# A change to a kernel

A Trainium2 kernel in raw Bass. Each change is traced through the code before it is run; then its result is given, and at the end why.

## The inputs

From the reference program:

~~~python
kernel_name = 'mk_seq_postln_d1_jaxref_r4_c8ba6e'
~~~

The reference program's inputs, by name, type and shape:

~~~text
L0_attn_x: float32 [4, 1024, 512]
L0_attn_Wk: float32 [512, 512]
L0_attn_bk: float32 [512]
L0_attn_Wv: float32 [512, 512]
L0_attn_bv: float32 [512]
L0_attn_Wr: float32 [512, 512]
L0_attn_br: float32 [512]
L0_attn_Wo: float32 [512, 512]
L0_attn_bo: float32 [512]
L0_attn_tmk: float32 [1, 1, 512]
L0_attn_tmv: float32 [1, 1, 512]
L0_attn_tmr: float32 [1, 1, 512]
L0_attn_time_decay: float32 [512]
L0_attn_time_first: float32 [512]
L0_ffn_wg: float32 [512, 8]
L0_ffn_W: float32 [8, 512, 512]
L0_ffn_b: float32 [8, 512]
~~~

## The kernel

This version passes the check below. Parts that the changes do not touch are left out, as marked.

~~~python
from contextlib import ExitStack
import concourse.bass as bass
from concourse import mybir
ALU = mybir.AluOpType
ACT = mybir.ActivationFunctionType
AX_X = mybir.AxisListType.X
F32 = mybir.dt.float32
F32R = mybir.dt.float32r
I32 = mybir.dt.int32
U32 = mybir.dt.uint32
P = 128
BATCH, TIME, H = 4, 1024, 512
EXPERTS = 8
CH = H // P
TB = 512
HALVES = TIME // TB
BLOCKS = BATCH * HALVES
PAIRS = CH // 2
CHUNKS = BLOCKS * CH
TPB = TB // P
TOKENS = BATCH * TIME
TILES = TOKENS // P
SORTED = TILES + EXPERTS - 1
LISTS = SORTED + SORTED % 2
RING = 6
PART = 8
ID_RING = 2 * RING
AHEAD = 5
EPS = 1e-5
EXPONENT_CAP = 27.0
SIGMOID_CAP = 2.0 ** 80
LN_SHIFT = 60
LN2 = 0.6931471805599453
# ... lines 34 to 42 stand in the diff
        eng.wait_ge(sem, value)
class Block:
    def __init__(self, i, batch, half, prev=True, prev2=True, last=False):
        self.i, self.batch, self.half = i, batch, half
        self.prev, self.prev2, self.last = prev, prev2, last
# ... lines 48 to 55 left out
def build(nc, x, xT, w_square, w_experts, vectors, bo, b_experts, wg, out):
    x1_rows = nc.dram_tensor("x1_rows", [TOKENS + 1, H], F32, kind="Internal").ap()
    with ExitStack() as ctx:
        cursor = [0]
        def place(name, shape, dtype, at=None):
            size = 4
            for n in shape[1:]:
                size *= n
            size = (size + 31) // 32 * 32
            offset = cursor[0] if at is None else at
            if at is None:
# ... lines 67 to 81 stand in the diff
        xb = place("xb", [P, CH, TB + 1], F32)
        temps_at = cursor[0]
        ee = place("ee", [P, 2, 2, TB], F32)
# ... lines 85 to 88 left out
        state = place("state", [P, 2, 3, TB + 1], F32)
        cursor[0] = max(cursor[0], temps_at + 4 * 11 * 1024)
        rows_at = cursor[0]
# ... lines 92 to 98 stand in the diff
        wgs = place("wgs", [P, CH, EXPERTS], F32)
        wdec = place("wdec", [P, CH], F32)
        uw = place("uw", [P, CH], F32)
        nbr = place("nbr", [P, CH], F32)
        cap_u = place("cap_u", [P, CH], F32)
        start_state = place("start_state", [P, CH, 3], F32)
        carry = place("carry", [P, CH, 3], F32)
        bn = place("bn", [P, TPB, 6], F32)
        stats = place("stats", [P, TPB, 2], F32)
        rstd = place("rstd", [P, TPB], F32)
        nmr = place("nmr", [P, TPB], F32)
# ... lines 110 to 117 stand in the diff
        iota_q = place("iota_q", [P, P], F32)
# ... lines 119 to 125 left out
        assert cursor[0] <= nc.sbuf_usable_end, cursor[0]
# ... lines 127 to 154 stand in the diff
        work = place("work", [P, EXPERTS, TILES], F32)
# ... lines 156 to 164 left out
        starts = place("starts", [P, EXPERTS], F32)
        after = place("after", [P, SORTED, EXPERTS], F32)
        assert cursor[0] <= rows_at, (cursor[0], rows_at)
        cursor[0] = rows_at
        tile_e = place("tile_e", [P, SORTED], F32)
        tile_ei = place("tile_ei", [P, SORTED], I32)
        gates = place("gates", [P, SORTED], F32)
        empty = place("empty", [P, SORTED], F32)
        ids = place("ids", [P, SORTED], U32)
        id_now = place("id_now", [P, ID_RING, 1], U32)
        bn2 = place("bn2", [P, RING, 6], F32)
# ... lines 176 to 182 stand in the diff
        vb = ctx.enter_context(nc.psum_tensor("vb", [P, TB], F32))
        rb = ctx.enter_context(nc.psum_tensor("rb", [P, TB], F32))
        y_ps = ctx.enter_context(nc.psum_tensor("y_ps", [P, 2, H], F32))
        t_ps = ctx.enter_context(nc.psum_tensor("t_ps", [P, CH, P], F32))
        lg_ps = ctx.enter_context(nc.psum_tensor("lg_ps", [P, TILES, EXPERTS], F32))
        y_banks = [y_ps[:, 0, :], y_ps[:, 1, :], kb[:], rb[:]]
        turn_banks = [vb[:], eb[:], t_ps[:].rearrange("p c q -> p (c q)"), kb[:]]
        vb_turned = vb[:].rearrange("p (c q) -> p c q", c=CH)
        list_ps = lg_ps[:].rearrange("p t e -> p (t e)")[:, 0:3 * LISTS]
        turned_ps = [t_ps[:], kb[:].rearrange("p (c q) -> p c q", c=CH)]
        def sem(name):
            return ctx.enter_context(nc.semaphore(name))
        waits_passed = sem("waits_passed")
# ... lines 196 to 202 stand in the diff
        x_loaded, x_padded, diffed, mixed_f32 = sem("x_loaded"), sem("x_padded"), sem("diffed"), sem("mixed_f32")
        mixed_hi, mixed_lo = sem("mixed_hi"), sem("mixed_lo")
        k_filled, v_filled, r_filled = sem("k_filled"), sem("v_filled"), sem("r_filled")
# ... lines 206 to 216 left out
        row_stored = [sem(f"row_stored{j}") for j in range(TPB)]
        y_filled, y_taken, bn_done, stats_done = sem("y_filled"), sem("y_taken"), sem("bn_done"), sem("stats_done")
        row_turned, x1T_moved = sem("row_turned"), sem("x1T_moved")
        var_ln, rstd_ready, nmr_ready, x1_ready = sem("var_ln"), sem("rstd_ready"), sem("nmr_ready"), sem("x1_ready")
        logits_done = sem("logits_done")
        route_const, routed, hot_ready, shifted = sem("route_const"), sem("routed"), sem("hot_ready"), sem("shifted")
# ... lines 223 to 232 stand in the diff
        scattered = [sem(f"scattered{n}") for n in range(RING)]
        def wait_apart(eng, sem, value):
            if not isinstance(value, int) or value > 0:
# ... lines 236 to 246 stand in the diff
        x1_v = x1_rows[0:TOKENS, :].rearrange("(n p) h -> n p h", p=P)
        w_v = w_square.rearrange("m (c p) o -> m p c o", p=P)
        we_v = w_experts.rearrange("e (c p) o -> e p c o", p=P)
        out_v = out.rearrange("b t h -> (b t) h")
        @block.sync
        def _(sp):
# ... lines 253 to 257 left out
            def load_rows(n, tiles, first=False):
                for j in tiles:
                    if not first:
                        wait_apart(sp, row_turned, n * TPB + (j + 1 - TPB))
                        wait_apart(sp, row_stored[j], n * 16)
                    sp.dma_start(rows[:, j], x_v[n * TPB + j]).then_inc(row_loaded[j], 16)
            def store_rows(n, tiles):
# ... lines 265 to 273 stand in the diff
                    wait_apart(sp, mixed_f32, i * 6 + 6)
# ... lines 275 to 288 stand in the diff
            for hp in range(2):
                half = slice(2 * hp, 2 * hp + 2)
                sp.dma_start(xb[:, half, 1:], xT_v[0, :, half, 0:TB]).then_inc(x_first[hp], 16)
# ... lines 292 to 299 stand in the diff
            sp.dma_start(wgs[:], wg.rearrange("(c p) e -> p c e", p=P)).then_inc(wg_loaded, 16)
            sp.wait_ge(consts_set, 1)
            sp.dma_start(x1_rows[TOKENS:TOKENS + 1, :], zero_row[:]).then_inc(zero_stored, 16)
# ... lines 303 to 323 stand in the diff
                g = i * CH + c
                if m == K:
                    bank, filled = kb[:], k_filled
                    wait(pe, d_ready, g)
                elif m == V:
                    bank, filled = vb[:], v_filled
                    wait(pe, evn_ready, g)
                else:
                    bank, filled = rb[:], r_filled
# ... lines 333 to 336 left out
                if first and m != K:
                    pe.wait_ge(w_lo, m + 2)
                o = c * P
                k = 0
                for h in range(CH):
                    if first and m == K and h % 2 == 0:
# ... lines 343 to 349 stand in the diff
            def bias_out(bank):
                pe.matmul(bank, ones[:], bo2[:], start=True, stop=False)
            def project_out(n, half, j):
                pe.wait_ge(wkv_done, n * 2 + 2)
# ... lines 354 to 360 stand in the diff
                    mm = pe.matmul(y_ps[:, j % 2, :], rw[:, half, c, j * P:(j + 1) * P], w_o[:, c, :],
                                   start=False, stop=(c == CH - 1))
                mm.then_inc(y_filled, 1)
            def turn_rows(n, j, bank=t_ps):
                pe.wait_ge(x1_ready, n * TPB + (j + 1))
                for c in range(CH):
                    mm = pe.transpose(bank[:, c, :], rows[:, j, c * P:(c + 1) * P], ident[:])
# ... lines 368 to 452 left out
            logits_before(3)
# ... lines 454 to 460 stand in the diff
                if j + 1 < TPB:
                    turn_last(j + 1)
                pe.wait_ge(x1T_moved, last * TPB + (j + 1))
                for c in range(CH):
                    mm = pe.matmul(lg_ps[:, last * TPB + j, :], x1T_last[:, j, c, :], wgs[:, c, :], start=(c == 0), stop=(c == CH - 1))
# ... lines 466 to 472 left out
            for t in range(TILES):
# ... lines 474 to 476 left out
                mm = pe.matmul(list_ps, place_q[:, t, :], place_list[:, t].rearrange("p w k -> p (w k)"),
                               start=(t == 0), stop=(t == TILES - 1))
# ... lines 479 to 505 stand in the diff
                for n in range(RING):
# ... lines 507 to 512 left out
        @block.scalar
# ... lines 514 to 520 stand in the diff
                act.wait_ge(r_filled, g + 1)
                act.activation(rb[:], rb[:], ACT.Exp, bias=nbr[:, c:c + 1], scale=-1.0).then_inc(er_ready, 1)
# ... lines 523 to 576 left out
            def norm(n, h):
                act.wait_ge(nmr_ready, n * 2 + (h + 1))
                for j in range(2 * h, 2 * h + 2):
                    act.activation(rows[:, j], rows[:, j], ACT.Identity, bias=nmr[:, j:j + 1],
                                   scale=rstd[:, j:j + 1]).then_inc(x1_ready, 1)
# ... lines 582 to 591 stand in the diff
            def step(s):
                i, m, m2 = s.i, s.i - 1, s.i - 2
                after = (1 - s.half, s.batch + s.half)
# ... lines 595 to 623 left out
                if not s.last:
                    mix_hi(i + 1, K, 1)
# ... lines 626 to 634 stand in the diff
                    enter_q(0, *after)
# ... lines 636 to 641 left out
# ... lines 642 to 649 stand in the diff
                if not s.last:
                    if s.half == 0:
# ... lines 652 to 665 left out
# ... lines 666 to 685 stand in the diff
# ... lines 686 to 691 left out
            last = BLOCKS - 1
            move_turned(last - 1, 0)
# ... lines 694 to 712 stand in the diff
                act.activation(x1T_last[:, j], turn_banks[j].rearrange("p (c q) -> p c q", c=CH), ACT.Copy).then_inc(x1T_moved, 1)
            norm_last(0)
# ... lines 715 to 732 stand in the diff
                act.wait_ge(var2_ln, k + 1)
                act.activation(rstd2[:, n:n + 1], rstd2[:, n:n + 1], ACT.Exp, scale=-0.5).then_inc(rstd2_ready, 1)
# ... lines 735 to 759 stand in the diff
# ... lines 760 to 762 left out
                pool.tensor_tensor(ee[:, p, b, :], ee[:, p, b, :], state[:, b, SB, 0:TB], ALU.add).then_inc(den_added, 1)
                pool.wait_ge(a_scanned, g + 1)
                pool.tensor_tensor(evn[:, p, b, :], evn[:, p, b, :], state[:, b, SA, 0:TB], ALU.add).then_inc(num_added, 1)
            def step(s):
# ... lines 767 to 771 left out
# ... lines 772 to 792 stand in the diff
            rc.append(pool.iota(iota_q[:], pattern=[[1, P]], base=0, channel_multiplier=0, allow_small_or_imprecise_dtypes=True))
            rc.append(pool.iota(steps[:], pattern=[[0, EXPERTS], [P, TILES]], base=0, channel_multiplier=0, allow_small_or_imprecise_dtypes=True))
            rc.append(pool.iota(iota_k[:], pattern=[[1, LISTS]], base=0, channel_multiplier=0, allow_small_or_imprecise_dtypes=True))
# ... lines 796 to 819 stand in the diff
                part_shape = [P, PART, 2, LISTS]
# ... lines 821 to 827 stand in the diff
                pool.indirect_dma_start(
                    out=xg[:, m % RING, :], out_offset=None, in_=x1_rows[:, :],
                    in_offset=bass.IndirectOffsetOnAxis(ap=id_now[:, m, :], axis=0)).then_inc(gathered[m % RING], 16)
# ... lines 831 to 855 left out
        def _(dve):
            def difference(n, batch=None):
# ... lines 858 to 862 left out
                dve.tensor_tensor(diff[:], xb[:, :, 1:], xb[:, :, 0:TB], ALU.subtract).then_inc(diffed, 1)
            def mix_matrix(n, m, hp):
                if not (isinstance(n, int) and n == 0 and m == K):
# ... lines 866 to 872 stand in the diff
            def running_max(i, c):
                g = i * CH + c
                dve.wait_ge(k_filled, g + 1)
# ... lines 876 to 934 left out
            def add_rows(n, j, bank=None):
                dve.wait_ge(row_loaded[j], n * 16 + 16)
                dve.wait_ge(y_filled, n * TPB + (j + 1))
                dve.tensor_tensor(rows[:, j], rows[:, j], y_ps[:, j % 2, :] if bank is None else bank, ALU.add).then_inc(y_taken, 1)
# ... lines 939 to 943 left out
            def statistics(n, j):
                dve.wait_ge(y_taken, n * TPB + (j + 3))
                dve.bn_stats(bn[:, j, :], rows[:, j]).then_inc(bn_done, 1)
# ... lines 947 to 1027 left out
            cs = [dve.memset(zero_row[:], 0.0), dve.memset(start_state[:], 0.0),
# ... lines 1029 to 1052 stand in the diff
            for hp in range(2):
                half = slice(2 * hp, 2 * hp + 2)
                dve.wait_ge(x_first[hp], 16)
                dve.tensor_tensor(diff[:, half], xb[:, half, 1:], xb[:, half, 0:TB], ALU.subtract).then_inc(diffed, 1)
                dve.wait_ge(diffed, hp + 1)
# ... lines 1058 to 1065 stand in the diff
            dve.tensor_tensor(b_split[:, LO], b_raw[:], b_split[:, HI].bitcast(F32), ALU.subtract).then_inc(b_lo, 1)
            mix_matrix(0, V, 0)
            mix_matrix(0, V, 1)
            first_lo(V, 0)
# ... lines 1070 to 1076 stand in the diff
            walk(dve, step, dve.Fori)
            last = BLOCKS - 1
# ... lines 1079 to 1082 left out
            def shift_last(j):
                dve.wait_ge(rstd_ready, last * 2 + (j + 1))
# ... lines 1085 to 1097 stand in the diff
                ins.then_inc(routed, 1)
# ... lines 1099 to 1136 left out
            dve.tensor_tensor(place_k[:], over(dest_f[:, 0, :, None], [P, TILES, LISTS]),
                              over(iota_k[:, None, :], [P, TILES, LISTS]), ALU.is_equal).then_inc(tile_placed, 1)
            dve.wait_ge(tile_placed, 1)
            dve.tensor_tensor(place_list[:, :, 0, :], place_k[:], over(token1[:, :, None], [P, TILES, LISTS]), ALU.mult)
            for t in range(0, TILES, PART):
# ... lines 1142 to 1172 stand in the diff
                dve.bn_aggr(stats2[:, n, :], bn2[:, n, :]).then_inc(stats2_done, 1)
            def shift2(k, n):
# ... lines 1175 to 1199 stand in the diff
    from concourse.bass_utils import run_bass_kernel_spmd
# ... lines 1201 to 1220 left out
~~~

## The check

Each version is built for the chip and then run in the instruction-level simulator with its race detector on. The run must end, and the outputs must be finite and agree with the reference within bounds. A version can fail by a data race, a semaphore race, a deadlock, NaN or inf, wrong values, a read of memory that it has not written, or a refusal by the build. The simulator fills memory that was never written with NaN and refuses most reads of bytes that still belong to an earlier tile.

## Change 1, to the kernel above

~~~diff
--- before.py
+++ after.py
@@ -34,9 +34,7 @@
 START = -1e30
 K, V, R, O = range(4)
 HI, LO = range(2)
-EXPERT_ORDER = (0, 3, 1, 4, 2, 5, 6, 7)
 SQ, SA, SB = range(3)
-BIAS_ROWS = 2 * EXPERTS
 VEC_BK, VEC_BV, VEC_BR, VEC_MK, VEC_MV, VEC_MR, VEC_DECAY, VEC_FIRST = range(8)
 def wait(eng, sem, value):
     if not isinstance(value, int) or value > 0:
@@ -67,15 +65,20 @@
                 cursor[0] += size
             return nc.alloc_sbuf_tensor_at(name, shape, dtype, offset=offset)
         base = nc.sbuf_base + (-nc.sbuf_base) % 32
-        cursor[0] = base
-        mat = 2 * CH * H * 4
-        w_kvr = place("w_kvr", [P, 3, 2, CH, H], F32R)
-        mixed = place("mixed", [P, 3, 2, CH, TB], F32R)
+        half_mat = CH * H * 4
+        mat = 2 * half_mat
+        part_at = {("w", K): base, ("x", K): base + mat, ("x", V): base + 2 * mat, ("w", V): base + 3 * mat,
+                   ("w", R): base + 4 * mat, ("x", R): base + 5 * mat}
+        w_kvr = [place(f"w_kvr{m}", [P, 2, CH, H], F32R, at=part_at["w", m]) for m in (K, V, R)]
+        mixed = [place(f"mixed{m}", [P, 2, CH, TB], F32R, at=part_at["x", m]) for m in (K, V, R)]
+        unsplit = [place(f"unsplit{m}", [P, 2, CH, TB], F32, at=part_at["x", m]) for m in (K, V, R)]
+        w_e = place("w_e", [P, EXPERTS, CH, H], F32, at=base)
+        assert EXPERTS * half_mat == 4 * mat
+        cursor[0] = base + 6 * mat
+        rw = place("rw", [P, HALVES, CH, TB], F32)
         w_o = place("w_o", [P, CH, H], F32)
-        rw = place("rw", [P, HALVES, CH, TB], F32)
-        cursor[0] = base + 8 * mat
-        w_e_bytes = EXPERTS * mat
-        unsplit = place("unsplit", [P, 3, 2, CH, TB], F32, at=base + 3 * mat)
+        pad_at = cursor[0]
+        cursor[0] += 4 * 4 * H
         diff_at = cursor[0]
         diff = place("diff", [P, CH, TB], F32)
         xb_at = cursor[0]
@@ -92,7 +95,6 @@
         rows = place("rows", [P, TPB, H], F32)
         x1T_at = cursor[0]
         x1T = place("x1T", [P, CH, P], F32)
-        bias_rows = place("bias_rows", [P, H], F32R)
         bo2 = place("bo2", [P, H], F32R)
         ident = place("ident", [P, P], F32)
         vec = place("vec", [P, 8, CH], F32)
@@ -110,8 +112,6 @@
         eps_t = place("eps_t", [P, 1], F32)
         cap_t = place("cap_t", [P, 1], F32)
         cap27 = place("cap27", [P, 1], F32)
-        part = place("part", [P, 1], F32)
-        part8 = place("part8", [P, 1], F32)
         behind = place("behind", [P, P], F32R)
         ones = place("ones", [P, P], F32R)
         one_t = place("one_t", [P, 1], F32)
@@ -127,28 +127,21 @@
         filled = place("filled", [P, P], F32, at=x1T_at)
         w_raw = [place(f"w_raw{m}", [P, CH, H], F32, at=at)
                  for m, at in enumerate((temps_at, temps_at + 4 * 4 * TB, temps_at + 4 * 8 * TB))]
-        raw_at = base + 7 * mat
-        b_raw = place("b_raw", [EXPERTS + 1, H], F32, at=raw_at)
-        b_split = place("b_split", [EXPERTS + 1, 2, H], F32R, at=raw_at + 4 * H)
-        zero_row = place("zero_row", [1, H], F32, at=raw_at + 4 * 3 * H)
-        w_e = place("w_e", [P, EXPERTS, 2, CH, H], F32R, at=base)
-        assert w_e_bytes == diff_at - base
-        we_raw = [place(f"we_raw{n}", [P, CH, H], F32, at=at) for n, at in enumerate((diff_at, xb_at))]
-        xgT = place("xgT", [P, 3, 2, CH, P], F32R, at=diff_at)
-        assert 4 * 3 * 2 * CH * P <= temps_at - diff_at
+        b_raw = place("b_raw", [1, H], F32, at=pad_at)
+        b_split = place("b_split", [1, 2, H], F32R, at=pad_at + 4 * H)
+        zero_row = place("zero_row", [1, H], F32, at=pad_at + 4 * 3 * H)
+        rows_last = place("rows_last", [P, TPB, H], F32, at=diff_at)
+        b_all = place("b_all", [P, EXPERTS, H], F32, at=part_at["w", R])
+        cursor[0] = part_at["x", R]
+        xg = place("xg", [P, RING, H], F32)
+        yo = place("yo", [P, RING, H], F32)
+        xgT = place("xgT", [P, 3, CH, P], F32)
+        assert cursor[0] <= part_at["x", R] + 2 * mat
         x1T_last = place("x1T_last", [P, TPB, CH, P], F32, at=temps_at)
         cursor[0] = temps_at
         place_q = place("place_q", [P, TILES, P], F32R)
         place_k = place("place_k", [P, TILES, LISTS], F32)
-        xg_at = cursor[0]
         place_list = place("place_list", [P, TILES, 3, LISTS], F32R)
-        arrays_at = cursor[0]
-        cursor[0] = temps_at
-        yo = place("yo", [P, RING, H], F32)
-        assert cursor[0] <= xg_at
-        xg = place("xg", [P, RING, H], F32, at=xg_at)
-        assert xg_at + 4 * RING * H <= rows_at
-        cursor[0] = arrays_at
         lg = place("lg", [P, TILES, EXPERTS], F32)
         hot = place("hot", [P, EXPERTS, TILES], F32R)
         gate_e = place("gate_e", [P, TILES, EXPERTS], F32)
@@ -176,7 +169,6 @@
         stats2 = place("stats2", [P, RING, 2], F32)
         rstd2 = place("rstd2", [P, RING], F32)
         nmr2 = place("nmr2", [P, RING], F32)
-        sel_e = place("sel_e", [P, 3, P], F32R)
         assert cursor[0] <= rows_at + 4 * (TPB * H + CH * P), cursor[0] - rows_at
         kb = ctx.enter_context(nc.psum_tensor("kb", [P, TB], F32))
         eb = ctx.enter_context(nc.psum_tensor("eb", [P, TB], F32))
@@ -196,7 +188,7 @@
         vec_loaded, w_loaded = sem("vec_loaded"), {n: sem(f"w_loaded{n}") for n in (V, R, O)}
         x_first, w_k_loaded = [sem(f"x_first{n}") for n in range(2)], [sem(f"w_k_loaded{n}") for n in range(2)]
         bias_zero = sem("bias_zero")
-        b_loaded, wg_loaded, bias_moved, zero_stored = sem("b_loaded"), sem("wg_loaded"), sem("bias_moved"), sem("zero_stored")
+        wg_loaded, bias_moved, zero_stored = sem("wg_loaded"), sem("bias_moved"), sem("zero_stored")
         consts_set, decay_exp, vec_ready = sem("consts_set"), sem("decay_exp"), sem("vec_ready")
         w_hi, w_lo, b_hi, b_lo = sem("w_hi"), sem("w_lo"), sem("b_hi"), sem("b_lo")
         ident_zero, ident_ready, bo_loaded = sem("ident_zero"), sem("ident_ready"), sem("bo_loaded")
@@ -223,10 +215,9 @@
         tile_placed, gate_split, gate_placed = sem("tile_placed"), sem("gate_split"), sem("gate_placed")
         gate_exp, counted, placed, listed = sem("gate_exp"), sem("counted"), sem("placed"), sem("listed")
         ids_ready, tiles_ready = sem("ids_ready"), sem("tiles_ready")
-        we_loaded = [sem(f"we_loaded{n}") for n in range(2)]
-        we_hi, we_lo = sem("we_hi"), [sem(f"we_lo{n}") for n in range(2)]
+        we_loaded, biases_loaded, last_loaded = sem("we_loaded"), sem("biases_loaded"), sem("last_loaded")
         id_set, gathered = sem("id_set"), [sem(f"gathered{n}") for n in range(RING)]
-        turned, turned_hi, turned_lo, sel_set = sem("turned"), sem("turned_hi"), sem("turned_lo"), sem("sel_set")
+        turned, turned_moved, bias_added = sem("turned"), sem("turned_moved"), sem("bias_added")
         expert_filled, bn2_done, stats2_done = sem("expert_filled"), sem("bn2_done"), sem("stats2_done")
         var2_ln, rstd2_ready, nmr2_ready, out_ready = (
             sem("var2_ln"), sem("rstd2_ready"), sem("nmr2_ready"), sem("out_ready"))
@@ -236,11 +227,6 @@
                 eng.wait_ge(sem, value)
                 if not isinstance(value, int):
                     eng.sem_inc(waits_passed, 1)
-        def expert_lo(eng, q):
-            e = EXPERT_ORDER[q]
-            eng.wait_ge(we_hi, q + 1)
-            eng.tensor_tensor(w_e[:, e, LO], we_raw[q % 2][:], w_e[:, e, HI].bitcast(F32),
-                              ALU.subtract).then_inc(we_lo[q % 2], 1)
         block = ctx.enter_context(nc.Block())
         xT_v = xT.rearrange("b (c p) t -> b p c t", p=P)
         x_v = x.rearrange("b (n p) h -> (b n) p h", p=P)
@@ -265,9 +251,9 @@
                 for j in tiles:
                     wait_apart(sp, x1_ready, n * TPB + (j + 1))
                     sp.dma_start(x1_v[n * TPB + j], rows[:, j]).then_inc(row_stored[j], 16)
-            def load_expert(q):
-                wait(sp, we_lo[q % 2], q // 2)
-                sp.dma_start(we_raw[q % 2][:], we_v[EXPERT_ORDER[q]]).then_inc(we_loaded[q % 2], 16)
+            def load_experts(experts):
+                for e in experts:
+                    sp.dma_start(w_e[:, e], we_v[e]).then_inc(we_loaded, 16)
             def step(s):
                 i, m = s.i, s.i - 1
                 if not s.last:
@@ -275,14 +261,17 @@
                     load_x(i + 1, s.batch + s.half, 1 - s.half)
                 else:
                     sp.wait_ge(mixed_f32, BLOCKS * 6)
-                    load_expert(0)
-                    load_expert(1)
+                    for j in range(TPB):
+                        sp.dma_start(rows_last[:, j], x_v[i * TPB + j]).then_inc(last_loaded, 16)
                 if not s.prev:
                     load_rows(0, range(TPB), first=True)
                 if s.prev2:
                     load_rows(m, (0, 1))
                     store_rows(i - 2, (2, 3))
                     load_rows(m, (2, 3))
+                if s.last:
+                    sp.wait_ge(k_filled, CHUNKS)
+                    load_experts(range(EXPERTS // 2))
                 if s.prev:
                     store_rows(m, (0, 1))
             sp.dma_start(vec[:], vectors).then_inc(vec_loaded, 16)
@@ -292,8 +281,7 @@
             for hp in range(2):
                 half = slice(2 * hp, 2 * hp + 2)
                 sp.dma_start(w_raw[K][:, half], w_v[K][:, half]).then_inc(w_k_loaded[hp], 16)
-            sp.dma_start(b_raw[0:EXPERTS, :], b_experts).then_inc(b_loaded, 16)
-            sp.dma_start(b_raw[EXPERTS:EXPERTS + 1, :], bo).then_inc(bo_loaded, 16)
+            sp.dma_start(b_raw[:], bo).then_inc(bo_loaded, 16)
             for n in (V, R):
                 sp.dma_start(w_raw[n][:], w_v[n]).then_inc(w_loaded[n], 16)
             sp.dma_start(w_o[:], w_v[O]).then_inc(w_loaded[O], 16)
@@ -303,21 +291,17 @@
             sp.wait_ge(b_lo, 1)
             sp.wait_ge(bias_zero, 1)
             for s in range(2):
-                sp.dma_start(bias_rows[s * EXPERTS:(s + 1) * EXPERTS, :].bitcast(F32),
-                             b_split[0:EXPERTS, s, :].bitcast(F32)).then_inc(bias_moved, 16)
-                sp.dma_start(bo2[s:s + 1, :].bitcast(F32),
-                             b_split[EXPERTS:EXPERTS + 1, s, :].bitcast(F32)).then_inc(bias_moved, 16)
+                sp.dma_start(bo2[s:s + 1, :].bitcast(F32), b_split[:, s, :].bitcast(F32)).then_inc(bias_moved, 16)
             walk(sp, step, sp.Fori)
-            load_expert(2)
-            load_rows(BLOCKS - 1, (0, 1))
-            load_expert(3)
+            sp.wait_ge(v_filled, CHUNKS)
+            load_experts(range(EXPERTS // 2, EXPERTS))
+            sp.wait_ge(r_filled, CHUNKS)
+            sp.dma_start(b_all[:].rearrange("p e o -> p (e o)"),
+                         b_experts.rearrange("e o -> (e o)").partition_broadcast(P)).then_inc(biases_loaded, 16)
             store_rows(BLOCKS - 2, (2, 3))
-            load_rows(BLOCKS - 1, (2, 3))
-            load_expert(4)
-            load_expert(5)
-            store_rows(BLOCKS - 1, range(TPB))
-            for q in range(6, EXPERTS):
-                load_expert(q)
+            for j in range(TPB):
+                sp.wait_ge(x1_ready, (BLOCKS - 1) * TPB + (j + 1))
+                sp.dma_start(x1_v[(BLOCKS - 1) * TPB + j], rows_last[:, j]).then_inc(row_stored[j], 16)
         @block.tensor
         def _(pe):
             def project(i, m, c):
@@ -343,7 +327,7 @@
                         pe.wait_ge(w_lo, h // 2 + 1)
                         pe.wait_ge(mixed_lo, h // 2 + 1)
                     for a, bb in ((HI, HI), (HI, LO), (LO, HI)):
-                        mm = pe.matmul(bank, w_kvr[:, m, a, h, o:o + P], mixed[:, m, bb, h, :],
+                        mm = pe.matmul(bank, w_kvr[m][:, a, h, o:o + P], mixed[m][:, bb, h, :],
                                        start=(k == 0), stop=(k == 3 * CH - 1))
                         k += 1
                 mm.then_inc(filled, 1)
@@ -354,7 +338,7 @@
                 pe.wait_ge(y_taken, n * TPB + (j + 1))
                 if isinstance(n, int) and n == 0 and j == 0:
                     pe.wait_ge(w_loaded[O], 16)
-                    pe.wait_ge(bias_moved, 64)
+                    pe.wait_ge(bias_moved, 32)
                     pe.wait_ge(route_const, 1)
                 bias_out(y_ps[:, j % 2, :])
                 for c in range(CH):
@@ -454,7 +438,7 @@
             def turn_last(j):
                 pe.wait_ge(x1_ready, last * TPB + (j + 1))
                 for c in range(CH):
-                    mm = pe.transpose(turn_banks[j][:, c * P:(c + 1) * P], rows[:, j, c * P:(c + 1) * P], ident[:])
+                    mm = pe.transpose(turn_banks[j][:, c * P:(c + 1) * P], rows_last[:, j, c * P:(c + 1) * P], ident[:])
                 mm.then_inc(row_turned, 1)
             turn_last(0)
             for j in range(TPB):
@@ -479,27 +463,23 @@
             mm.then_inc(listed, 1)
             def turn(k, r, n):
                 pe.wait_ge(gathered[n], r * 16 + 16)
-                wait(pe, turned_lo, k - 1)
+                wait(pe, turned_moved, k - 1)
                 for c in range(CH):
                     mm = pe.transpose(turned_ps[n % 2][:, c, :], xg[:, n, c * P:(c + 1) * P], ident[:])
                 mm.then_inc(turned, 1)
             def expert(k, n):
                 parity, third = n % 2, n % 3
                 e = pe.value_load(tile_ei[0:1, bass.ds(k, 1)], min_val=0, max_val=EXPERTS - 1)
-                pe.wait_ge(turned_lo, k + 1)
-                pe.wait_ge(sel_set, k + 1)
+                pe.wait_ge(turned_moved, k + 1)
                 pe.wait_ge(y_taken, k + (TILES + 1))
-                pe.matmul(y_ps[:, parity, :], sel_e[:, third, :], bias_rows[:], start=True, stop=False)
                 for c in range(CH):
-                    for a, bb in ((HI, HI), (HI, LO), (LO, HI)):
-                        mm = pe.matmul(y_ps[:, parity, :], xgT[:, third, a, c, :],
-                                       w_e[:, bass.ds(e, 1), bb, c, :].rearrange("p u o -> p (u o)"),
-                                       start=False, stop=(c == CH - 1 and (a, bb) == (LO, HI)))
+                    mm = pe.matmul(y_ps[:, parity, :], xgT[:, third, c, :],
+                                   w_e[:, bass.ds(e, 1), c, :].rearrange("p u o -> p (u o)"),
+                                   start=(c == 0), stop=(c == CH - 1))
                 mm.then_inc(expert_filled, 1)
             pe.wait_ge(tiles_ready, 1)
             pe.wait_ge(ids_ready, 1)
-            for n in range(2):
-                pe.wait_ge(we_lo[n], EXPERTS // 2)
+            pe.wait_ge(we_loaded, EXPERTS * 16)
             turn(0, 0, 0)
             turn(1, 0, 1)
             with pe.Fori(0, SORTED // RING) as r:
@@ -514,7 +494,7 @@
         def _(act):
             def mix_hi(n, m, hp):
                 act.wait_ge(mixed_f32, n * 6 + (2 * m + hp + 1))
-                act.activation(mixed[:, m, HI, 2 * hp:2 * hp + 2, :], unsplit[:, m, LO, 2 * hp:2 * hp + 2, :],
+                act.activation(mixed[m][:, HI, 2 * hp:2 * hp + 2, :], unsplit[m][:, LO, 2 * hp:2 * hp + 2, :],
                                ACT.Copy).then_inc(mixed_hi, 1)
             def gate_r(i, c):
                 g = i * CH + c
@@ -582,10 +562,6 @@
             def move_turned(n, j, bank=t_ps):
                 act.wait_ge(row_turned, n * TPB + (j + 1))
                 act.activation(x1T[:], bank[:], ACT.Copy).then_inc(x1T_moved, 1)
-            def expert_hi(q):
-                e = EXPERT_ORDER[q]
-                act.wait_ge(we_loaded[q % 2], q // 2 * 16 + 16)
-                act.activation(w_e[:, e, HI], we_raw[q % 2][:], ACT.Copy).then_inc(we_hi, 1)
             def weight(i, c):
                 weight_arg(i, c)
                 weight_now(i, c)
@@ -626,9 +602,6 @@
                 if s.prev2:
                     move_turned(m2, 2)
                 reciprocal_guess(i, 0)
-                if s.last:
-                    act.wait_ge(k_filled, CHUNKS)
-                    expert_hi(0)
                 if s.half == 0:
                     keep(i, 2)
                 if not s.last:
@@ -642,8 +615,6 @@
                 if not s.last:
                     mix_hi(i + 1, V, 0)
                     mix_hi(i + 1, V, 1)
-                else:
-                    expert_hi(1)
                 gate_r(i, 2)
                 if s.prev:
                     deviation(m, 0)
@@ -666,20 +637,19 @@
             act.activation(wdec[:], vec[:, VEC_DECAY, :], ACT.Exp).then_inc(decay_exp, 1)
             for hp in range(2):
                 act.wait_ge(w_k_loaded[hp], 16)
-                act.activation(w_kvr[:, K, HI, 2 * hp:2 * hp + 2], w_raw[K][:, 2 * hp:2 * hp + 2], ACT.Copy).then_inc(w_hi, 1)
+                act.activation(w_kvr[K][:, HI, 2 * hp:2 * hp + 2], w_raw[K][:, 2 * hp:2 * hp + 2], ACT.Copy).then_inc(w_hi, 1)
             mix_hi(0, K, 0)
             mix_hi(0, K, 1)
-            act.wait_ge(b_loaded, 16)
             act.wait_ge(bo_loaded, 16)
             act.activation(b_split[:, HI], b_raw[:], ACT.Copy).then_inc(b_hi, 1)
             act.wait_ge(w_loaded[V], 16)
-            act.activation(w_kvr[:, V, HI], w_raw[V][:], ACT.Copy).then_inc(w_hi, 1)
+            act.activation(w_kvr[V][:, HI], w_raw[V][:], ACT.Copy).then_inc(w_hi, 1)
             mix_hi(0, V, 0)
             mix_hi(0, V, 1)
             act.wait_ge(w_loaded[R], 16)
-            act.activation(w_kvr[:, R, HI], w_raw[R][:], ACT.Copy).then_inc(w_hi, 1)
+            act.activation(w_kvr[R][:, HI], w_raw[R][:], ACT.Copy).then_inc(w_hi, 1)
             act.wait_ge(consts_set, 1)
-            act.wait_ge(vec_ready, 6)
+            act.wait_ge(vec_ready, 4)
             enter_q(0, 0, 0)
             enter_q(1, 0, 0)
             enter_ab(0, 0, 0, 0)
@@ -694,19 +664,17 @@
             move_turned(last - 1, 1)
             reciprocal_guess(last, 1)
             deviation(last - 1, 1)
-            expert_hi(2)
             norm(last - 1, 1)
             move_turned(last - 1, 2)
             act.wait_ge(logits_done, last * TPB - 1)
             move_turned(last - 1, 3, vb_turned)
-            expert_hi(3)
             def norm_last(j):
                 act.wait_ge(stats_done, last * TPB + (j + 1))
                 act.activation(rstd[:, j:j + 1], stats[:, j, 1:2], ACT.Ln, bias=eps_t[:]).then_inc(var_ln, 1)
                 act.wait_ge(var_ln, last * 2 + (j + 1))
                 act.activation(rstd[:, j:j + 1], rstd[:, j:j + 1], ACT.Exp, scale=-0.5).then_inc(rstd_ready, 1)
                 act.wait_ge(nmr_ready, last * 2 + (j + 1))
-                act.activation(rows[:, j], rows[:, j], ACT.Identity, bias=nmr[:, j:j + 1],
+                act.activation(rows_last[:, j], rows_last[:, j], ACT.Identity, bias=nmr[:, j:j + 1],
                                scale=rstd[:, j:j + 1]).then_inc(x1_ready, 1)
             def move_last(j):
                 act.wait_ge(row_turned, last * TPB + (j + 1))
@@ -715,18 +683,13 @@
             for j in range(1, TPB):
                 norm_last(j)
                 move_last(j - 1)
-            expert_hi(4)
             move_last(TPB - 1)
             act.wait_ge(shifted, 1)
             act.activation(gate_e[:], lg[:], ACT.Exp).then_inc(gate_exp, 1)
-            expert_hi(5)
-            act.wait_ge(y_filled, TILES)
-            expert_hi(6)
-            expert_hi(7)
-            def turned_split_hi(k, n):
+            def move_gathered(k, n):
                 act.wait_ge(turned, k + 1)
                 wait(act, expert_filled, k - 2)
-                act.activation(xgT[:, n % 3, HI], turned_ps[n % 2], ACT.Copy).then_inc(turned_hi, 1)
+                act.activation(xgT[:, n % 3], turned_ps[n % 2], ACT.Copy).then_inc(turned_moved, 1)
             def norm2(k, n):
                 act.wait_ge(stats2_done, k + 1)
                 act.activation(rstd2[:, n:n + 1], stats2[:, n, 1:2], ACT.Ln, bias=eps_t[:]).then_inc(var2_ln, 1)
@@ -735,25 +698,23 @@
                 act.wait_ge(nmr2_ready, k + 1)
                 act.activation(yo[:, n], yo[:, n], ACT.Identity, bias=nmr2[:, n:n + 1],
                                scale=rstd2[:, n:n + 1]).then_inc(out_ready, 1)
-            for n in range(2):
-                act.wait_ge(we_lo[n], EXPERTS // 2)
             for k in range(3):
-                turned_split_hi(k, k)
+                move_gathered(k, k)
             rounds = (SORTED - 3) // RING
             with act.Fori(0, rounds) as r:
                 for n in range(RING):
-                    turned_split_hi(r * RING + (n + 3), (n + 3) % RING)
+                    move_gathered(r * RING + (n + 3), (n + 3) % RING)
                     norm2(r * RING + n, n)
             for k in range(rounds * RING, SORTED):
                 if k + 3 < SORTED:
-                    turned_split_hi(k + 3, (k + 3) % RING)
+                    move_gathered(k + 3, (k + 3) % RING)
                 norm2(k, k % RING)
         @block.gpsimd
         def _(pool):
             def mix_lo(n, m, hp):
                 pool.wait_ge(mixed_hi, n * 6 + (2 * m + hp + 1))
-                pool.tensor_tensor(mixed[:, m, LO, 2 * hp:2 * hp + 2, :], unsplit[:, m, LO, 2 * hp:2 * hp + 2, :],
-                                   mixed[:, m, HI, 2 * hp:2 * hp + 2, :].bitcast(F32),
+                pool.tensor_tensor(mixed[m][:, LO, 2 * hp:2 * hp + 2, :], unsplit[m][:, LO, 2 * hp:2 * hp + 2, :],
+                                   mixed[m][:, HI, 2 * hp:2 * hp + 2, :].bitcast(F32),
                                    ALU.subtract).then_inc(mixed_lo, 1)
             def leave(i, c):
                 g = i * CH + c
@@ -772,21 +733,15 @@
                 if not s.last:
                     mix_lo(i + 1, K, 0)
                     mix_lo(i + 1, K, 1)
-                else:
-                    expert_lo(pool, 0)
                 leave(i, 2)
                 if not s.last:
                     mix_lo(i + 1, V, 0)
                     mix_lo(i + 1, V, 1)
-                else:
-                    expert_lo(pool, 1)
                 leave(i, 3)
             pool.memset(ident[:], 0.0).then_inc(ident_zero, 1)
             pool.wait_ge(ident_zero, 1)
             pool.affine_select(out=ident[:], in_=ident[:], compare_op=ALU.not_equal, fill=1.0, base=0,
                                pattern=[[-1, P]], channel_multiplier=1).then_inc(ident_ready, 1)
-            pool.iota(part[:], pattern=[[0, 1]], base=0, channel_multiplier=1,
-                      allow_small_or_imprecise_dtypes=True).then_inc(ident_zero, 1)
             rc = []
             rc.append(pool.memset(filled[:], 0.0))
             rc.append(pool.memset(segment[:], 1.0))
@@ -796,24 +751,22 @@
             rc.append(pool.iota(token1[:], pattern=[[P, TILES]], base=1, channel_multiplier=1, allow_small_or_imprecise_dtypes=True))
             rc.append(pool.iota(rank8[:], pattern=[[-1, EXPERTS]], base=EXPERTS, channel_multiplier=0, allow_small_or_imprecise_dtypes=True))
             rc[-1].then_inc(ident_zero, 1)
-            pool.wait_ge(ident_zero, 3)
+            pool.wait_ge(ident_zero, 2)
             pool.memset(segment[:, :, 0:1], 0.0)
             pool.affine_select(out=behind[:], in_=filled[:], compare_op=ALU.is_gt, fill=-1.0, base=0,
                                pattern=[[1, P]], channel_multiplier=-1).then_inc(ident_zero, 1)
+            pool.wait_ge(ident_zero, 3)
+            pool.memset(filled[:], 1.0).then_inc(ident_zero, 1)
             pool.wait_ge(ident_zero, 4)
-            pool.memset(filled[:], 1.0).then_inc(ident_zero, 1)
-            pool.wait_ge(ident_zero, 5)
             pool.tensor_copy(ones[:], filled[:]).then_inc(route_const, 1)
             for hp in range(2):
                 pool.wait_ge(w_hi, hp + 1)
                 half = slice(2 * hp, 2 * hp + 2)
-                pool.tensor_tensor(w_kvr[:, K, LO, half], w_raw[K][:, half], w_kvr[:, K, HI, half].bitcast(F32), ALU.subtract).then_inc(w_lo, 1)
+                pool.tensor_tensor(w_kvr[K][:, LO, half], w_raw[K][:, half], w_kvr[K][:, HI, half].bitcast(F32), ALU.subtract).then_inc(w_lo, 1)
             for m in (V, R):
                 pool.wait_ge(w_hi, m + 2)
-                pool.tensor_tensor(w_kvr[:, m, LO], w_raw[m][:], w_kvr[:, m, HI].bitcast(F32), ALU.subtract).then_inc(w_lo, 1)
+                pool.tensor_tensor(w_kvr[m][:, LO], w_raw[m][:], w_kvr[m][:, HI].bitcast(F32), ALU.subtract).then_inc(w_lo, 1)
             walk(pool, step, pool.Fori)
-            for q in (2, 3, 5):
-                expert_lo(pool, q)
             pool.wait_ge(gate_split, 1)
             pool.wait_ge(tile_placed, 1)
             for t in range(0, TILES, PART):
@@ -821,7 +774,6 @@
                 pool.tensor_tensor(place_list[:, t:t + PART, 1:3, :], place_k[:, t:t + PART, None, :].to_broadcast(part_shape),
                                    gate_parts[:, :, t:t + PART].rearrange("p w t -> p t w").bitcast(F32)[:, :, :, None].to_broadcast(part_shape),
                                    ALU.mult).then_inc(gate_placed, 1)
-            expert_lo(pool, 6)
             def gather(k, m):
                 pool.tensor_copy(id_now[:, m, :], ids[:, bass.ds(k, 1)]).then_inc(id_set, 1)
                 wait_apart(pool, id_set, k + 1)
@@ -866,7 +818,7 @@
                     dve.wait_ge(diffed, n + 2)
                 wait(dve, (k_filled, v_filled, r_filled)[m], n * CH)
                 for h in range(2 * hp, 2 * hp + 2):
-                    ins = dve.scalar_tensor_tensor(out=unsplit[:, m, LO, h, :], in0=diff[:, h, :],
+                    ins = dve.scalar_tensor_tensor(out=unsplit[m][:, LO, h, :], in0=diff[:, h, :],
                                                    scalar=vec[:, VEC_MK + m, h:h + 1], in1=xb[:, h, 0:TB],
                                                    op0=ALU.mult, op1=ALU.add)
                 ins.then_inc(mixed_f32, 1)
@@ -1029,24 +981,18 @@
                   dve.memset(eps_t[:], EPS), dve.memset(cap_t[:], -LN_SHIFT * LN2), dve.memset(cap27[:], EXPONENT_CAP),
                   dve.memset(one_t[:], 1.0)]
             cs[-1].then_inc(consts_set, 1)
-            dve.memset(bias_rows[:].bitcast(F32), 0.0)
             dve.memset(bo2[:].bitcast(F32), 0.0).then_inc(bias_zero, 1)
             dve.wait_ge(consts_set, 1)
-            dve.wait_ge(ident_zero, 2)
-            dve.tensor_scalar(part8[:], part[:], float(EXPERTS), float(EXPERTS), ALU.is_ge, ALU.mult).then_inc(vec_ready, 1)
-            dve.wait_ge(vec_ready, 1)
-            dve.tensor_tensor(part8[:], part[:], part8[:], ALU.subtract).then_inc(vec_ready, 1)
-            dve.wait_ge(vec_ready, 2)
             dve.wait_ge(vec_loaded, 16)
             dve.tensor_scalar(start_state[:, :, SQ], vec[:, VEC_BK, :], -1.0, START, ALU.mult, ALU.add)
             dve.tensor_scalar(nbr[:], vec[:, VEC_BR, :], -1.0, None, ALU.mult).then_inc(vec_ready, 1)
             dve.wait_ge(decay_exp, 1)
             dve.tensor_scalar(wdec[:], wdec[:], -1.0, None, ALU.mult).then_inc(vec_ready, 1)
+            dve.wait_ge(vec_ready, 2)
+            dve.tensor_tensor(uw[:], vec[:, VEC_FIRST, :], wdec[:], ALU.add).then_inc(vec_ready, 1)
+            dve.wait_ge(vec_ready, 3)
+            dve.tensor_scalar(cap_u[:], uw[:], -1.0, EXPONENT_CAP, ALU.mult, ALU.add).then_inc(vec_ready, 1)
             dve.wait_ge(vec_ready, 4)
-            dve.tensor_tensor(uw[:], vec[:, VEC_FIRST, :], wdec[:], ALU.add).then_inc(vec_ready, 1)
-            dve.wait_ge(vec_ready, 5)
-            dve.tensor_scalar(cap_u[:], uw[:], -1.0, EXPONENT_CAP, ALU.mult, ALU.add).then_inc(vec_ready, 1)
-            dve.wait_ge(vec_ready, 6)
             dve.sem_inc(y_taken, 2)
             dve.memset(xb[:, :, 0:1], 0.0).then_inc(x_padded, 1)
             dve.wait_ge(x_padded, 1)
@@ -1058,8 +1004,8 @@
                 mix_matrix(0, K, hp)
             def first_lo(m, hp):
                 dve.wait_ge(mixed_hi, 2 * m + hp + 1)
-                dve.tensor_tensor(mixed[:, m, LO, 2 * hp:2 * hp + 2, :], unsplit[:, m, LO, 2 * hp:2 * hp + 2, :],
-                                  mixed[:, m, HI, 2 * hp:2 * hp + 2, :].bitcast(F32), ALU.subtract).then_inc(mixed_lo, 1)
+                dve.tensor_tensor(mixed[m][:, LO, 2 * hp:2 * hp + 2, :], unsplit[m][:, LO, 2 * hp:2 * hp + 2, :],
+                                  mixed[m][:, HI, 2 * hp:2 * hp + 2, :].bitcast(F32), ALU.subtract).then_inc(mixed_lo, 1)
             first_lo(K, 0)
             first_lo(K, 1)
             dve.wait_ge(b_hi, 1)
@@ -1070,7 +1016,7 @@
             first_lo(V, 1)
             mix_matrix(0, R, 0)
             mix_matrix(0, R, 1)
-            dve.wait_ge(bias_moved, 64)
+            dve.wait_ge(bias_moved, 32)
             dve.wait_ge(zero_stored, 16)
             running_max(0, 0)
             distance(0, 0)
@@ -1085,13 +1031,15 @@
                 dve.scalar_tensor_tensor(out=nmr[:, j:j + 1], in0=stats[:, j, 0:1], scalar=-1.0, in1=rstd[:, j:j + 1],
                                          op0=ALU.mult, op1=ALU.mult).then_inc(nmr_ready, 1)
             for j in range(TPB):
-                add_rows(last, j, y_banks[j])
-                statistics(last, j)
+                dve.wait_ge(last_loaded, TPB * 16)
+                dve.wait_ge(y_filled, last * TPB + (j + 1))
+                dve.tensor_tensor(rows_last[:, j], rows_last[:, j], y_banks[j], ALU.add).then_inc(y_taken, 1)
+                dve.wait_ge(y_taken, last * TPB + (j + 3))
+                dve.bn_stats(bn[:, j, :], rows_last[:, j]).then_inc(bn_done, 1)
                 if j:
                     shift_last(j - 1)
                 aggregate(last, j)
             shift_last(TPB - 1)
-            expert_lo(dve, 4)
             chain = [0]
             def link(ins):
                 chain[0] += 1
@@ -1142,31 +1090,32 @@
                 part_shape = [P, PART, P]
                 dve.tensor_tensor(place_q[:, t:t + PART, :], over(dest_f[:, 1, t:t + PART, None], part_shape),
                                   over(iota_q[:, None, :], part_shape), ALU.is_equal).then_inc(placed, 1)
-            for j in range(TPB):
-                dve.wait_ge(row_stored[j], BLOCKS * 16)
             link(dve.tensor_tensor(after[:], over(iota_k[:, 0:SORTED, None], [P, SORTED, EXPERTS]),
                                    over(ends[:, None, :], [P, SORTED, EXPERTS]), ALU.is_ge))
             link(dve.tensor_reduce(tile_e[:], after[:], AX_X, ALU.add))
             link(dve.tensor_scalar(tile_e[:], tile_e[:], float(EXPERTS - 1), None, ALU.min))
+            for j in range(TPB):
+                dve.wait_ge(row_stored[j], BLOCKS * 16)
             dve.tensor_copy(tile_ei[:], tile_e[:]).then_inc(tiles_ready, 1)
-            expert_lo(dve, 7)
+            dve.wait_ge(tiles_ready, 1)
             dve.wait_ge(listed, 1)
             link(dve.tensor_scalar(empty[:], list_ps[:, 0:SORTED], 0.0, float(TOKENS + 1), ALU.is_equal, ALU.mult))
             dve.scalar_tensor_tensor(out=ids[:], in0=list_ps[:, 0:SORTED], scalar=-1.0, in1=empty[:],
                                      op0=ALU.add, op1=ALU.add).then_inc(ids_ready, 1)
             link(dve.tensor_copy(gates[:], list_ps[:, LISTS:LISTS + SORTED]))
             link(dve.tensor_tensor(gates[:], gates[:], list_ps[:, 2 * LISTS:2 * LISTS + SORTED], ALU.add))
-            def turned_split_lo(k, n):
-                dve.wait_ge(turned_hi, k + 1)
-                dve.tensor_tensor(xgT[:, n % 3, LO], turned_ps[n % 2], xgT[:, n % 3, HI].bitcast(F32), ALU.subtract).then_inc(turned_lo, 1)
-                wait(dve, expert_filled, k - 2)
-                dve.tensor_scalar(sel_e[:, n % 3], tile_e[:, bass.ds(k, 1)].to_broadcast([P, P]),
-                                  part8[:], None, ALU.is_equal).then_inc(sel_set, 1)
-            def add_gathered(k, r, n):
+            def add_bias(k, r, n):
+                dve.wait_ge(gathered[n], r * 16 + 16)
+                wait(dve, scattered[n], r * 16)
+                e = dve.value_load(tile_ei[0:1, bass.ds(k, 1)], min_val=0, max_val=EXPERTS - 1)
+                dve.scalar_tensor_tensor(out=yo[:, n], in0=b_all[:, bass.ds(e, 1), :].rearrange("p u o -> p (u o)"),
+                                         scalar=gates[:, bass.ds(k, 1)], in1=xg[:, n],
+                                         op0=ALU.mult, op1=ALU.add).then_inc(bias_added, 1)
+            def add_gathered(k, n):
                 dve.wait_ge(expert_filled, k + 1)
-                wait(dve, scattered[n], r * 16)
+                dve.wait_ge(bias_added, k + 1)
                 dve.scalar_tensor_tensor(out=yo[:, n], in0=y_ps[:, n % 2, :], scalar=gates[:, bass.ds(k, 1)],
-                                         in1=xg[:, n], op0=ALU.mult, op1=ALU.add).then_inc(y_taken, 1)
+                                         in1=yo[:, n], op0=ALU.mult, op1=ALU.add).then_inc(y_taken, 1)
                 dve.wait_ge(y_taken, k + (TILES + 3))
                 dve.bn_stats(bn2[:, n, :], yo[:, n]).then_inc(bn2_done, 1)
                 wait_apart(dve, bn2_done, k + 1)
@@ -1175,25 +1124,27 @@
                 dve.wait_ge(rstd2_ready, k + 1)
                 dve.scalar_tensor_tensor(out=nmr2[:, n:n + 1], in0=stats2[:, n, 0:1], scalar=-1.0, in1=rstd2[:, n:n + 1],
                                          op0=ALU.mult, op1=ALU.mult).then_inc(nmr2_ready, 1)
-            for k in range(3):
-                turned_split_lo(k, k)
-            add_gathered(0, 0, 0)
-            rounds = (SORTED - 3) // RING
+            dve.wait_ge(biases_loaded, 16)
+            add_bias(0, 0, 0)
+            add_bias(1, 0, 1)
+            add_gathered(0, 0)
+            rounds = (SORTED - 2) // RING
             def step(r, n):
-                turned_split_lo(r * RING + (n + 3), (n + 3) % RING)
-                shift2(r * RING + n, n)
-                add_gathered(r * RING + (n + 1), r + (n + 1) // RING, (n + 1) % RING)
+                k = r * RING + n
+                add_bias(k + 2, r + (n + 2) // RING, (n + 2) % RING)
+                shift2(k, n)
+                add_gathered(k + 1, (n + 1) % RING)
             for n in range(RING):
                 step(0, n)
             with dve.Fori(1, rounds) as r:
                 for n in range(RING):
                     step(r, n)
             for k in range(rounds * RING, SORTED):
-                if k + 3 < SORTED:
-                    turned_split_lo(k + 3, (k + 3) % RING)
+                if k + 2 < SORTED:
+                    add_bias(k + 2, (k + 2) // RING, (k + 2) % RING)
                 shift2(k, k % RING)
                 if k + 1 < SORTED:
-                    add_gathered(k + 1, (k + 1) // RING, (k + 1) % RING)
+                    add_gathered(k + 1, (k + 1) % RING)
 def kernel(**inputs):
     import numpy as np
     import concourse.bacc as bacc
~~~

### Trace

1. Hunks in order.
   - Constants: `EXPERT_ORDER` and `BIAS_ROWS` go.
   - Layout: `w_kvr`, `mixed` and `unsplit` become lists placed by `part_at`. `w_e` becomes F32 at `base`, followed by `rw`, `w_o` and a pad.
   - `bias_rows`, `part`, `part8` and `sel_e` go. `rows_last` sits at `diff_at`, `b_all` in the R weights, and `xg`, `yo`, `xgT` in x R and `rw`.
   - Semaphores: `we_loaded`, `biases_loaded`, `last_loaded`, `turned_moved` and `bias_added` are new.
   - sp: `load_experts`, `rows_last` loads, and no `load_rows(BLOCKS - 1, ...)`.
   - PE: plain F32 expert matmuls. ACT: `move_gathered`. Pool: fewer ops and renumbered `ident_zero`.
   - DVE: `vec_ready` renumbered, last block on `rows_last`, the `row_stored` waits moved, and `add_bias` added.

2. Layout. `mat` = 2*4*512*4 = 16384 bytes. Six parts end at base + 98304. `rw` takes 16384, `w_o` 8192 and the pad 8192, giving base + 131072 = base + 8*mat, the old `diff_at`. The later arrays shrink, so the space limit is no issue. `xg` 12288 + `yo` 12288 + `xgT` 6144 = 30720, below the asserted 32768.

3. Can the expert loads overwrite live operands? Experts 0 to 3 cover 32 KiB, which is w K and x K. They are issued after `sp.wait_ge(k_filled, CHUNKS)`, when the last K matmul is complete. Experts 4 to 7 cover x V and w V, after `v_filled`. `b_all` is 8*512*4 = 16384 bytes on w R, after `r_filled`. The matmuls themselves waited on `mixed_lo` and `w_lo`, so the earlier writers are ordered as well.

4. Does sp block for ever at `k_filled` in the last step? The loads of `rows_last` and both `load_rows(m, ...)` calls precede that wait. Only stores come after it, and no printed wait of the K projection needs them.

5. `rows_last` is 8192 bytes, exactly `diff`. Its loads follow `mixed_f32 >= BLOCKS * 6`, after the final read of `diff`. DVE waits `last_loaded` at 64 = 4*16, the full count, so all four rows have landed.

6. Start-up counts. `ident_zero`: memset 1, `rc[-1]` 2, `affine_select` 3, memset 4; waits 2, 3, 4 agree. `vec_ready`: `nbr` 1, `wdec` 2, `uw` 3, `cap_u` 4; waits 2, 3, 4 and ACT's 4 agree. `bias_moved` gets two DMAs, 32, and both waits say 32. `b_raw` at pad 0, `b_split` at 2048 and `zero_row` at 6144 are disjoint.

7. Expert pipeline. `turn(k)` waits `turned_moved` k-1, so the bank of k-2 has been copied. `move_gathered(k)` waits `expert_filled` k-2, so the `xgT` slot of k-3 is free. PE accumulates with `start=(c == 0)`, which resets the bank. `w_e` is covered by `we_loaded` at 128, every load. These close on the printed waits.

8. `add_bias` trips. SORTED = 39. The prologue does k = 0, 1 and step k does k+2. With `rounds` = 37//6 = 6, the loop ends at k = 35 with bias 37, and the tail k = 36 does 38. Slot 2 of trip 8 waits `scattered[2]` at 16, the store of trip 2; that trip was normalised before step 6. `bias_added` reaches k+1 before `add_gathered(k)`. `value_load` reads `tile_ei` behind `dve.wait_ge(tiles_ready, 1)`. The waits ahead of the `gather` calls are left out; `y_taken` for k comes after both DVE reads of `xg`.

9. Does `yo` or `xgT` hit live `rw`? DVE waited `y_filled` up to the last row, and PE's last `rw` reads precede that. ACT writes `xgT` only after `turned`, later on PE.

10. Moved waits. Before, DVE waited `row_stored[j] >= BLOCKS * 16` for all j, then wrote `after` and `tile_e`. Now `after` and `link(dve.tensor_reduce(tile_e[:], after[:], AX_X, ALU.add))` come first, then the `min`, then the waits. Where do these lie? `after` is asserted to end by `rows_at`, so it is harmless. `tile_e` is placed immediately after `cursor[0] = rows_at`: 39*4 = 156 bytes at the start of `rows[:, 0]`.

11. Who last reads `rows[:, 0]`? Block 6 still uses `rows`. In the last step sp issues `store_rows(m, (0, 1))`, with m = 6, a DMA that reads `rows[:, 0]` and raises `row_stored[0]` from 96 to 112. The old program also had `load_rows(BLOCKS - 1, (0, 1))`, whose `wait_apart(sp, row_stored[j], n * 16)` waited for 112; that call is gone. The new last stores wait only on `x1_ready`.

12. Is the DMA ordered before the `tile_e` write by some other path? DVE's `last_loaded` wait covers DMAs issued earlier on the queue. `x1_ready`, `row_turned` and `logits_done` order ACT and PE, not the DMA's read. `biases_loaded` is waited much later. The Trainium skill's DMA page says completion is not FIFO per issuing engine and that the completion semaphore is the ordering available. DVE's printed wait for that store, `row_stored[0] >= 128`, stands after both `tile_e` writes. Lines 1099 to 1136 are left out and cannot be argued from; the printed lines give no order.

13. Does the rest of that area have the same fault? `tile_ei`, `empty`, `ids` and `gates` are written after the moved waits, and `id_now` and `bn2` later still. The 128 count needs both the block 6 and block 7 stores in full, so the absence of a wait at 112 does not weaken it.

14. Forecast. Only one fault stands: the DVE writes of `tile_e` into bytes of `rows[:, 0]` that block 6's store DMA reads, with no semaphore between. In time the store is probably long finished, so values would come out right, but a race detector that follows ordering should report the pair. The expected result is a data race; the remaining doubt is an unseen wait or a detector that looks only at overlap in time.

Verdict before the run: it fails with a data race (chance of passing: 21 in 100).

### Result

The version failed with a data race.

~~~text
RaceCondition: Single-core race (core 0)
WRITE(tile_e_130) without proper synchronization with prior op READ(rows_69) that updates row_stored0 to 112, but this WRITE only waited on row_stored0 >= 96. The prior op is SDMA packets on HWDGE queue of SP (qSPDynamicHW) engines 0,1,2,3,4,5,6,7,8,9,10,11,12,13,14,15 (#80 on engine 0).
Prior Instruction I-407 :  SP DMACopy wait:S[x1_ready]>=25 out=[dt.float32@x1_rows_set+1572864:[[512, 128], [1, 512]]] in=[dt.float32@rows_69_set:[[2048, 128], [1, 512]]] queue=qSPDynamicHW mode=Copy oob_is_err=True cce_op=AluOpType.bypass single_packet=False ant_dge_precooked=True  update:S[row_stored0]+=16
Current Instruction I-5310 : DVE TensorReduce wait:S[routed]>=20 out=[dt.float32@tile_e_130_set:[[39, 128], [1, 39]]] in=[dt.float32@after_129_set:[[312, 128], [8, 39], [1, 8]]] op=AluOpType.add axis=AxisListType.X  update:S[routed]++1
~~~

## Trying a fix

Steps 10 to 12 found this. The prior READ of `rows`, raising `row_stored0` to 112, is block 6's store; the WRITE is I-5310 on `tile_e`, covered only to 96. The full 128 wait must precede `tile_e`; `after` may stay ahead.

~~~diff
--- before.py
+++ after.py
@@ -1093,8 +1093,8 @@
             link(dve.tensor_tensor(after[:], over(iota_k[:, 0:SORTED, None], [P, SORTED, EXPERTS]),
                                    over(ends[:, None, :], [P, SORTED, EXPERTS]), ALU.is_ge))
+            for j in range(TPB):
+                dve.wait_ge(row_stored[j], BLOCKS * 16)
             link(dve.tensor_reduce(tile_e[:], after[:], AX_X, ALU.add))
             link(dve.tensor_scalar(tile_e[:], tile_e[:], float(EXPERTS - 1), None, ALU.min))
-            for j in range(TPB):
-                dve.wait_ge(row_stored[j], BLOCKS * 16)
             dve.tensor_copy(tile_ei[:], tile_e[:]).then_inc(tiles_ready, 1)
             dve.wait_ge(tiles_ready, 1)
~~~

Count 128 on `row_stored[0]` needs the stores of blocks 6 and 7 in full, so every read of `rows[:, 0]` by a store ends before `tile_e` is written. The last stores need only `x1_ready`, raised before the routing, so no cycle is added. No space or count changes. The remaining risk is a second fault in the expert phase or a left-out line that this race hid. Chance of passing: 85 in 100.

The patched version passed the check.

The run confirms that waiting for 128 before `tile_e` cures the race; the patched version was not run on a chip. It gives up the overlap of the reduce and the `min` with the last stores. Since `tile_e` lies in `rows[:, 0]`, `row_stored[0]` alone could wait there. "The last stores need only `x1_ready`" is false: on sp, `v_filled` and `r_filled` waits come first.

## Why change 1 failed

The rule is from the Trainium skill's DMA page: a DMA is known finished at its semaphore's full increment, not at an intermediate value. Before the change, DVE's `row_stored` waits stood ahead of both `after` and `tile_e`.

On a chip a late store could therefore send `tile_e` values into `x1_rows`. The distance in time makes that unlikely; not run.

The trace in hindsight. The forecast was right. Steps 10 to 12 decided it.
Step 1 lists `we_loaded` as new: the name existed before as a list of two semaphores and is now a single one.
Step 4, "Only stores come after it": `load_experts(range(EXPERTS // 2))` also follows the wait, before the stores.
Step 8, "both DVE reads of `xg`": one read per trip remains, in `add_bias`; `add_gathered` now takes `in1=yo[:, n]`.
Step 13 places `id_now` "later still", though its order on Pool rests partly on left-out lines; step 8 flags its own.
The result settles step 14's doubts, about an unseen wait and about a detector that looks only at overlap in time. The patched version passed, so no second fault showed behind this one.

To carry over. When a change moves a completion wait below some writes, or drops a load that carried one, list each access now above it and compare its bytes with every DMA still in flight: a write with their sources and destinations, a read with their destinations, including buffers placed at another's offset.
